# A change to a kernel

A Trainium2 kernel in raw Bass for eight cores. Each change is traced through the code before it is run; then its result is given, and at the end why.

## The inputs

From the reference program:

~~~python
kernel_name = 'mk_sandwich_d1_jaxref_1024_dc8a4d'
def setup_inputs(seed: int = 0):
    np.random.seed(seed)
    _w = jnp.asarray
    def _L0_attn_setup():
        import jax, jax.numpy as jnp
        import numpy as np
        D_MODEL = 1024
        N_HEAD = 16
        SEQ = 2048
        BATCH = 2
        key = jax.random.key(seed)
        x = jax.random.normal(key, (BATCH, SEQ, D_MODEL), dtype=jnp.float32)
        return {'x': x}
    _L0_attn_in = _L0_attn_setup()
    def _L0_ffn_setup():
        import jax, jax.numpy as jnp
        import numpy as np
        def _binarize(w):
            alpha = jax.lax.stop_gradient(jnp.mean(jnp.abs(w), axis=1, keepdims=True))
            bw = alpha * jnp.sign(w)
            return w + jax.lax.stop_gradient(bw - w)
        key = jax.random.key(seed)
        k1, k2, k3, k4, k5 = jax.random.split(key, 5)
        D, H = (1024, 4096)
        x = jax.random.normal(k1, (64, 196, D), dtype=jnp.float32)
        w1 = jax.random.normal(k2, (H, D), dtype=jnp.float32) * 0.02
        b1 = jax.random.normal(k3, (H,), dtype=jnp.float32) * 0.02
        w2 = jax.random.normal(k4, (D, H), dtype=jnp.float32) * 0.02
        b2 = jax.random.normal(k5, (D,), dtype=jnp.float32) * 0.02
        return {'x': x, 'w1': w1, 'b1': b1, 'w2': w2, 'b2': b2}
    _L0_ffn_in = _L0_ffn_setup()
    _d = {
        "L0_attn_x": _L0_attn_in["x"],
        "L0_ffn_w1": _L0_ffn_in["w1"],
        "L0_ffn_b1": _L0_ffn_in["b1"],
        "L0_ffn_w2": _L0_ffn_in["w2"],
        "L0_ffn_b2": _L0_ffn_in["b2"],
    }
    _x0 = _d["L0_attn_x"]
    _d["L0_attn_x"] = jax.random.normal(jax.random.fold_in(jax.random.key(seed), 1), (8, 4096, 1024), dtype=_x0.dtype)
    del _x0
    return _d
~~~

## The kernel

This version passes the check below.

~~~python
import numpy as np
import concourse.bass as bass
import concourse.mybir as mybir
from concourse import bass_utils as _bass_utils
from concourse.bass_utils import run_bass_kernel_spmd
if not getattr(_bass_utils, "_ldw_patch", False):
    _orig_run_command = _bass_utils.run_command
    def _run_command_ldw(argv, **kwargs):
        try:
            argv = ["--enable-ldw-opt=true" if a == "--enable-ldw-opt=false"
                    else a for a in argv]
        except TypeError:
            pass
        return _orig_run_command(argv, **kwargs)
    _bass_utils.run_command = _run_command_ldw
    _bass_utils._ldw_patch = True
F32 = mybir.dt.float32
BF16 = mybir.dt.bfloat16
SIGN = mybir.dt.float8e4
U8 = mybir.dt.uint8
AF = mybir.ActivationFunctionType
ALU = mybir.AluOpType
AX = mybir.AxisListType
P = 128
D = 1024
H = 16
HD = 64
HFF = 4096
EPS = 1e-5
S = 4096
NW = S // 512
KCN = S // 128
NP = H // 2
VW = 130
SHIFT = 56.0
NB = 4
NX = 4
STAGE = (20, 20, 22, 22, 24, 24, 26, 60)
LOAD_AT, LOAD, AHEAD, GATE = 12.0, 2.8, 9.0, 2.2
def plan():
    steps, first = [], []
    for w in range(NW):
        first.append(len(steps))
        for p in range(NP):
            for kc in range(4 * (w + 1)):
                steps.append((w, p, kc, max(0, P * (kc - 4 * w))))
    NS = len(steps)
    first.append(NS)
    order = []
    pe, act, dve, pool = 0.0, 0.0, 0.0, 0.0
    table = "exp"
    tiles = [("ln1", n) for n in range(8)]
    for w in range(NW):
        tiles += [("st", 4 * w + t) for t in range(4)]
        if w + 2 < NW:
            tiles += [("ln1", 4 * (w + 2) + t) for t in range(4)]
    stage_of = {t: 0 for t in tiles}
    ready = {t: 0.0 for t in tiles}
    loaded = {t: 7.0 + 3.0 * i for i, t in enumerate(tiles[:4])}
    xn_free = [0.0] * 4
    normed = [None] * NW
    t2_done = [None] * NW
    t1_done = [None] * NW
    steps_done = {}
    exp_done, mask_done, masks, sc_at = {}, {}, [], 0
    signed, turned, sign_done = 0, 0, {}
    w1_done, w2_done = None, None
    raw2_done = 0.0
    banks, uses, held = [0.0, 0.0], [0, 0], None
    piece = 0
    evac, gelu_done, gelu_next, half_done = {}, {}, 0, 0.0
    lnq, acc = [], {}
    def vector(at, cost):
        nonlocal dve
        dve = max(dve, at) + cost - 0.08
        return dve
    def power(at):
        nonlocal pool
        pool = max(pool, at) + 0.8
        return pool + 0.1
    def bank():
        return sum(uses) % 2 if held is None else 1 - held
    def spot(s):
        return s < NS and steps[s][2] >= 4 * steps[s][0] - 1
    def try_tiles():
        nonlocal pe, xn_free
        open_ = [i for i, t in enumerate(tiles) if stage_of[t] < 4][:4]
        for i in open_:
            t = tiles[i]
            kind, n = t
            w = n // 4
            st = stage_of[t]
            if i >= 4 and t not in loaded:
                if tiles[i - 4] not in steps_done:
                    break
                loaded[t] = steps_done[tiles[i - 4]] + (12.0 if pe < 150 else 6.0)
            if kind == "ln1":
                if w >= 2 and sc_at < first[w - 1] + (first[w] - first[w - 1]) * (n % 4 + 1) // 6:
                    continue
            elif normed[w] is None:
                continue
            if ready[t] > pe + 0.1:
                continue
            if st == 0:
                at = loaded[t] if kind == "ln1" else normed[w] + 0.1
                if at > pe + 0.1 or dve > pe + 0.5 or (w >= 2 and spot(sc_at)):
                    continue
                order.append(("ln1s", n) if kind == "ln1" else ("ystat", w, n % 4))
                ready[t] = power(vector(at, 1.75) + 0.1)
                stage_of[t] = 1
                return True
            if st == 1 and kind == "st":
                if loaded[t] > pe or dve > pe + 0.5 or (w >= 2 and spot(sc_at)):
                    continue
                order.append(("x1", w, n % 4))
                ready[t] = power(vector(ready[t], 3.1) + 0.1)
                stage_of[t] = 2
                return True
            if st in (1, 2):
                if i >= 8 and (stage_of[tiles[i - 4]] < 4 or xn_free[i % 4] > pe) or dve > pe + 0.5:
                    continue
                order.append(("ln1a", n) if kind == "ln1" else ("xn2", w, n % 4))
                ready[t] = vector(ready[t], 0.82) + 0.2
                stage_of[t] = 3
                return True
            b = bank()
            if banks[b] > pe or (i and stage_of[tiles[i - 1]] < 4):
                continue
            if kind == "st" and w >= 2 and piece < 128 * (w - 2) + 64:
                continue
            if kind == "st" and w == 1 and turned < 64:
                continue
            order.append(("t1", n) if kind == "ln1" else ("t2", w, n % 4))
            pe = max(pe, ready[t]) + 0.55
            uses[b] += 1
            banks[b] = vector(pe + 0.2, 0.7) + 0.1
            stage_of[t] = 4
            steps_done[t] = pe + 1.0
            xn_free[i % 4] = pe if kind == "st" else 1e9
            if kind == "ln1" and n % 4 == 3:
                xn_free = [pe + 8.0] * 4
            if n % 4 == 3:
                (t1_done if kind == "ln1" else t2_done)[w] = banks[b]
            return True
        return False
    def try_prep():
        nonlocal pe, act, dve, signed, turned, w1_done, w2_done
        if turned < signed:
            i = turned
            b = bank()
            if sign_done[i] <= pe and banks[b] <= pe:
                order.append(("w1b", i) if i < 32 else ("w2t", (i - 32) // 4, (i - 32) % 4))
                pe += 0.55
                uses[b] += 1
                banks[b] = vector(pe + 0.2, 0.7) + 0.1
                turned += 1
                if i == 31:
                    w1_done = pe + 1.0
                if i == 63:
                    w2_done = pe + 1.0
                return True
        i = signed
        if i < 64:
            if (turned >= i - 3 and LOAD_AT + LOAD * (i + 1) <= pe and act <= pe + GATE
                    and (i % 2 or dve <= pe + 1.2)):
                order.append(("w1a", i) if i < 32 else ("w2a", (i - 32) // 4, i % 4))
                act = max(act, pe) + (1.95 if i % 2 else 0.92)
                sign_done[i] = act + 0.1
                if i % 2 == 0:
                    sign_done[i] = max(sign_done[i], vector(pe, 1.21) + 0.1)
                signed += 1
                return True
        return False
    def kept(s):
        if s < 0:
            return True
        w, p, kc, c0 = steps[s]
        return w == 0 or kc < 4 * w + 3 or all(stage_of[("st", 4 * w - 4 + t)] >= 2 for t in range(4))
    def late(s):
        total = 0
        for w in range(NW - 1):
            a = first[w + 1] + STAGE[w]
            b = first[w + 2] + STAGE[w + 1]
            total += 128 * min(max(s - a, 0), b - a) // (b - a)
        return total
    def try_piece():
        nonlocal pe, piece, held, gelu_next
        if piece >= 128 * NW:
            return False
        w, i = piece // 128, piece % 128
        if i < 64:
            hc, half = i // 2, i % 2
            if half == 0:
                if t2_done[w] is None or t2_done[w] > pe or w1_done is None or w1_done > pe:
                    return False
                if w and hc < 8 and acc.get((w - 1, hc // 2), 1e9) > pe + 1.0:
                    return False
                b = bank()
                if banks[b] > pe:
                    return False
                if hc >= 8 and gelu_done.get((w, (hc - 8) // 4), 1e9) > pe + 1.0:
                    return False
                held = b
                uses[b] += 1
            order.append(("f1", w, hc, half))
            pe += 0.864
            if half:
                b, held = held, None
                banks[b] = vector(pe + 0.2, 0.81) + 0.1
                evac[(w, hc)] = banks[b]
        else:
            u, j = (i - 64) // 8, i % 8
            if gelu_done.get((w, j), 1e9) > pe:
                return False
            if j == 0:
                b = bank()
                if banks[b] > pe or w2_done is None:
                    return False
                held = b
                uses[b] += 1
            order.append(("f2", w, u // 2, u % 2, j))
            pe += 0.864
            if j == 7:
                b, held = held, None
                banks[b] = vector(pe + 0.2, 0.7) + 0.1
                vector(banks[b], 0.7)
                if u % 2:
                    lnq.append([0, w, u // 2, banks[b] + 0.6])
        piece += 1
        return True
    def try_gelu():
        nonlocal act, table, gelu_next
        w, b = gelu_next // 4, gelu_next % 4
        if w >= NW or evac.get((w, 8 * b + 7), 1e9) > pe + 0.2 or (w == 0 and w2_done is None and b >= 2):
            return False
        order.append(("gelu", w, b))
        act = max(act, pe) + (1.3 if table == "exp" else 0.0)
        table = "gelu"
        for i in range(2):
            act += 1.9
            gelu_done[(w, 2 * b + i)] = act + 0.1
        gelu_next += 1
        return True
    def try_last():
        if not lnq or lnq[0][3] > pe + 0.2 or dve > pe + 0.5:
            return False
        st, w, t, at = lnq[0]
        if st == 0:
            order.append(("ln3", w, t))
            lnq[0] = [1, w, t, power(vector(at, 1.75) + 0.1)]
        else:
            order.append(("fin", w, t))
            acc[(w, t)] = vector(at, 1.1) + 7.0
            lnq.pop(0)
        return True
    def put_mask(force):
        if masks and (force or exp_done[masks[0]] < pe + 0.3):
            s = masks.pop(0)
            order.append(("mask", s))
            mask_done[s] = vector(exp_done[s] + 0.1, 0.3) + 0.1
            return True
        return False
    av_at, norm_done = 0, 0.0
    def value(s, more=False):
        nonlocal pe, norm_done
        w, p, kc, c0 = steps[s]
        while s in masks:
            put_mask(True)
        order.append(("av", s))
        pe = max(pe, exp_done[s] + 0.1, mask_done.get(s, 0.0))
        if kc == 0:
            pe = max(pe, norm_done)
        pe += 0.03 * 2 * (4 - c0 // P) + (0.0 if more else 0.1)
        if kc == 4 * w + 3:
            order.append(("norm", w, p))
            norm_done = vector(pe + 0.2, 0.95) + 0.1
            if p == NP - 1:
                normed[w] = norm_done
    def step(s, more=False):
        nonlocal pe, act, table
        w, p, kc, c0 = steps[s]
        if s >= 2:
            pe = max(pe, exp_done[s - 2] + 0.1)
        order.append(("sc", s))
        pe += 0.216 * (512 - c0) / 512 + (0.0 if more else 0.1)
        act = max(act, pe + 0.25) + (1.3 if table != "exp" else 0.0)
        table = "exp"
        act += 0.1 + 0.82 * (512 - c0) / 512
        exp_done[s] = act
        if kc >= 4 * w:
            masks.append(s)
    while sc_at < NS or av_at < NS or piece < 128 * NW or lnq or try_last():
        while try_gelu() or put_mask(False):
            pass
        if try_last():
            continue
        if try_tiles() or try_prep():
            continue
        s = sc_at
        behind = piece < late(s)
        can = (s < NS and t1_done[steps[s][0]] is not None and t1_done[steps[s][0]] + 0.1 <= pe
               and (s < 2 or exp_done[s - 2] <= pe + 0.1) and kept(s - 2)
               and (s < first[1] or w2_done is not None or act <= pe + AHEAD))
        if behind and try_piece():
            continue
        if can:
            step(s)
            sc_at += 1
            two = (s >= 2 and s + 1 < NS and exp_done[s - 1] <= pe + 0.2 and kept(s - 1)
                   and t1_done[steps[s + 1][0]] is not None and t1_done[steps[s + 1][0]] + 0.1 <= pe)
            if two:
                step(s + 1, True)
                sc_at += 1
            if s >= 2:
                value(s - 2)
                av_at = s - 1
            if two:
                value(s - 1, True)
                av_at = s
            continue
        if s == NS and av_at < NS and exp_done[av_at] <= pe + 0.1:
            value(av_at)
            av_at += 1
            continue
        if try_piece():
            continue
        pe += 0.05
    return steps, order, tiles
def build_program():
    nc = bass.Bass("TRN2", target_bir_lowering=False)
    x_in = nc.dram_tensor("x_in", [KCN, P, D], F32, kind="ExternalInput").ap()
    w1_in = nc.dram_tensor("w1_in", [32, P, D], F32, kind="ExternalInput").ap()
    b1_in = nc.dram_tensor("b1_in", [P, 32], F32, kind="ExternalInput").ap()
    w2_in = nc.dram_tensor("w2_in", [8, P, HFF], F32, kind="ExternalInput").ap()
    b2_in = nc.dram_tensor("b2_in", [1, D], F32, kind="ExternalInput").ap()
    out_t = nc.dram_tensor("out", [KCN, P, D], F32, kind="ExternalOutput").ap()
    scr_a = nc.dram_tensor("scr_a", [1, D], F32, kind="Internal").ap()
    scr_k = nc.dram_tensor("scr_k", [NP, P, S], BF16, kind="Internal").ap()
    scr_v = nc.dram_tensor("scr_v", [NP, P, KCN, VW], BF16, kind="Internal").ap()
    def sb(name, shape, dtype):
        return nc.alloc_sbuf_tensor(name, shape, dtype).ap()
    ident = sb("ident", [P, P], BF16)
    tril01 = sb("tril01", [P, P], BF16)
    b2b = sb("b2b", [P, D], F32)
    stat = sb("stat", [P, 232], F32)
    taken = [0]
    def col(n):
        taken[0] += n
        return stat[:, taken[0] - n:taken[0]]
    mhalf, alpha1, b1_sb, a2p, alpha2, nby = col(1), col(32), col(32), col(32), col(8), col(KCN)
    bn = col(12)
    mv1, ve1, rs1 = [col(2) for _ in range(4)], [col(1) for _ in range(4)], [col(1) for _ in range(4)]
    mvy, vey, rsy = [col(2) for _ in range(4)], [col(1) for _ in range(4)], [col(1) for _ in range(4)]
    mv2, ve2, rs2 = [col(2) for _ in range(4)], [col(1) for _ in range(4)], [col(1) for _ in range(4)]
    mv3, ve3, rs3 = [col(2) for _ in range(4)], [col(1) for _ in range(4)], [col(1) for _ in range(4)]
    nb3 = [col(1) for _ in range(4)]
    rden = col(8).rearrange("p (h q) -> p h q", h=2)
    w1r = sb("w1r", [P, 32, 8, P], SIGN)
    w2r = sb("w2r", [P, 32, D], SIGN)
    al2b = sb("al2b", [P, D], F32)
    kt = [sb(f"kt{i}", [P, 512], BF16) for i in range(NB)]
    vt = [sb(f"vt{i}", [P, 4, VW], BF16) for i in range(NB)]
    kq = [sb(f"kq{i}", [P, NP, 512], BF16) for i in range(2)]
    PT = [sb(f"PT{i}", [P, 2, 512], BF16) for i in range(3)]
    xn2f = [sb(f"xn2f{i}", [P, 8, 512], BF16) for i in range(2)]
    y_win = sb("y_win", [P, 4, D], F32)
    xr = [sb(f"xr{i}", [P, D], F32) for i in range(NX)]
    xn = sb("xn", [P, NP, 4, VW], BF16)
    gh = nc.alloc_sbuf_tensor("gh", [P, 49152], U8)
    gbase = nc.lookup_mloc(gh).addr
    def at(name, shape, dtype, off):
        return nc.alloc_sbuf_tensor_at(name, shape, dtype, offset=gbase + off).ap()
    g = at("g", [P, 32, 512], BF16, 0)
    hst = at("hst", [P, 8, 512], F32, 32768)
    o2 = [at(f"o2_{t}", [P, D], F32, 32768 + 4096 * t) for t in range(4)]
    sw = [xn2f[1][:, 2 * i:2 * i + 2, :].rearrange("p a q -> p (a q)") for i in range(4)]
    w2raw = [at(f"w2raw{i}", [P, D], F32, 16384 + 4096 * i) for i in range(4)]
    v0 = at("v0", [P, NP, 4, VW], BF16, 0)
    w1raw = [at(f"w1raw{i}", [P, D], F32, 32768 + 4096 * i) for i in range(4)]
    ps_s = [nc.alloc_psum_tensor(f"ps_s{i}", [P, 2, 512], F32).ap() for i in range(2)]
    ps_av = nc.alloc_psum_tensor("ps_av", [P, 2, 512], F32).ap()
    ps_f = [nc.alloc_psum_tensor(f"ps_f{i}", [P, 512], F32).ap() for i in range(2)]
    ps_fb = [ps_f[i].bitcast(BF16) for i in range(2)]
    av_sum = bass.AP(ps_av.tensor, 0, [[1024, P], [512 + HD, 2], [66, 4]])
    av_val = bass.AP(ps_av.tensor, 1, [[1024, P], [512 - 1, 2], [66, 4], [1, HD]])
    steps, order, tiles = plan()
    TILE = {t: i for i, t in enumerate(tiles)}
    NS = len(steps)
    PLACE = {ev: i for i, ev in enumerate(order)}
    USE, uses, held = {}, [0, 0], None
    for ev in order:
        if (ev[0] in ("t1", "t2", "w1b", "w2t") or (ev[0] == "f1" and ev[3] == 0)
                or (ev[0] == "f2" and ev[4] == 0)):
            b = sum(uses) % 2 if held is None else 1 - held
            USE[ev] = (b, uses[b])
            uses[b] += 1
            if ev[0] in ("f1", "f2"):
                held = b
        elif (ev[0] == "f1" and ev[3] == 1) or (ev[0] == "f2" and ev[4] == 7):
            held = None
    def drained(eng, *events):
        for b in range(2):
            last = max([USE[ev][1] + 1 for ev in events if USE[ev][0] == b], default=0)
            if last:
                eng.wait_ge(s_free[b], last)
    VN, KN, VLAST, KLAST = {}, {}, {}, {}
    vlist, klist = [], []
    for w in range(1, NW):
        for p in range(NP):
            for c in range(w + 1):
                VN[(w, p, c)] = len(vlist)
                vlist.append((w, p, c))
                if c < w:
                    KN[(w, p, c)] = len(klist)
                    klist.append((w, p, c))
    for s, (w, p, kc, c0) in enumerate(steps):
        if w:
            VLAST[VN[(w, p, kc // 4)]] = s
        if kc < 4 * w:
            KLAST[KN[(w, p, kc // 4)]] = s
    PAIR_END = {(w, p): s for s, (w, p, kc, c0) in enumerate(steps) if kc == 4 * w + 3}
    MASKN, n = {}, 0
    for ev in order:
        if ev[0] == "mask":
            n += 1
            MASKN[ev[1]] = n
    sem = nc.alloc_semaphore
    s_cst = sem("s_cst")
    s_b1 = sem("s_b1")
    s_b2 = sem("s_b2")
    s_dv = sem("s_dv")
    s_sc = sem("s_sc")
    s_exp = sem("s_exp")
    s_mask = sem("s_mask")
    s_av = sem("s_av")
    s_norm = sem("s_norm")
    s_full = [sem(f"s_full{i}") for i in range(2)]
    s_free = [sem(f"s_free{i}") for i in range(2)]
    s_v = [sem(f"s_v{i}") for i in range(NB)]
    s_k = [sem(f"s_k{i}") for i in range(NB)]
    s_xr = [sem(f"s_xr{i}") for i in range(NX)]
    s_vwin0 = sem("s_vwin0")
    s_ve1 = sem("s_ve1")
    s_rs1 = sem("s_rs1")
    s_xn = sem("s_xn")
    s_vst = sem("s_vst")
    s_kst = sem("s_kst")
    s_vey = sem("s_vey")
    s_rsy = sem("s_rsy")
    s_x1 = sem("s_x1")
    s_x1st = [sem(f"s_x1st{t}") for t in range(4)]
    s_ve2 = sem("s_ve2")
    s_rs2 = sem("s_rs2")
    s_xn2 = sem("s_xn2")
    s_gel = sem("s_gel")
    s_ve3 = sem("s_ve3")
    s_rs3 = sem("s_rs3")
    s_fin = sem("s_fin")
    s_acc = [sem(f"s_acc{t}") for t in range(4)]
    s_w1d = [sem(f"s_w1d{i}") for i in range(4)]
    s_w1s = sem("s_w1s")
    s_w1r = sem("s_w1r")
    s_w2d = [sem(f"s_w2d{i}") for i in range(4)]
    s_w2s = sem("s_w2s")
    s_w2r = sem("s_w2r")
    s_w1a = sem("s_w1a")
    s_w2a = sem("s_w2a")
    s_al2 = sem("s_al2")
    s_al2st = sem("s_al2st")
    s_al2b = sem("s_al2b")
    with nc.Block() as block:
        @block.tensor
        def pe_program(pe):
            pe.wait_ge(s_cst, 7)
            for ev in order:
                name = ev[0]
                if name == "sc":
                    s = ev[1]
                    w, p, kc, c0 = steps[s]
                    pair = NP * w + p
                    if kc == 0 and p == 0:
                        drained(pe, *[("t1", 4 * w + t) for t in range(4)])
                    query = kq[w % 2][:, p, :]
                    if kc < 4 * w:
                        n = KN[(w, p, kc // 4)]
                        if kc % 4 == 0:
                            pe.wait_ge(s_k[n % NB], 16 * (n // NB + 1))
                        keys = kt[n % NB]
                    else:
                        keys = query
                    for h in range(2):
                        mm = pe.matmul(ps_s[s % 2][:, h, c0:512],
                                       keys[64 * h:64 * h + 64, P * (kc % 4):P * (kc % 4 + 1)],
                                       query[64 * h:64 * h + 64, c0:512],
                                       start=True, stop=True)
                        if h == 0 and s >= 2:
                            mm._wait_ge(s_exp, s - 1)
                    mm.then_inc(s_sc, 1)
                elif name == "av":
                    s = ev[1]
                    w, p, kc, c0 = steps[s]
                    pair = NP * w + p
                    if w == 0:
                        values = v0[:, p, kc, :]
                    else:
                        n = VN[(w, p, kc // 4)]
                        values = vt[n % NB][:, kc % 4, :]
                        if kc % 4 == 0:
                            pe.wait_ge(s_v[n % NB], 16 * (n // NB + 1))
                    if kc == 0 and pair >= 1:
                        pe.wait_ge(s_norm, pair)
                    if kc >= 4 * w:
                        pe.wait_ge(s_mask, MASKN[s])
                    first = True
                    for h in range(2):
                        for qb in range(c0 // P, 4):
                            mm = pe.matmul(ps_av[:, h, 66 * qb:66 * qb + 65],
                                           PT[s % 3][:, h, P * qb:P * (qb + 1)],
                                           values[:, 65 * h:65 * h + 65],
                                           start=(kc == 0 and qb == 0), stop=(kc == 4 * w + qb),
                                           skip_group_check=True)
                            if first:
                                mm._wait_ge(s_exp, s + 1)
                                first = False
                    mm.then_inc(s_av, 1)
                elif name == "t1":
                    tc = ev[1]
                    b, u = USE[ev]
                    pe.wait_ge(s_xn, tc + 1)
                    rows = (v0 if tc < 4 else xn)[:, :, tc % 4, :]
                    for a in range(NP):
                        tr = pe.transpose(ps_fb[b][:, P * a:P * (a + 1)], rows[:, a, 1:P + 1], ident)
                        if a == 0 and u:
                            tr._wait_ge(s_free[b], u)
                    tr.then_inc(s_full[b], 1)
                elif name == "t2":
                    w, t = ev[1:]
                    b, u = USE[ev]
                    n = 4 * w + t
                    pe.wait_ge(s_xn2, n + 1)
                    for a in range(8):
                        tr = pe.transpose(ps_fb[b][:, P * a:P * (a + 1)],
                                          xn[:, a, t, 1:P + 1], ident)
                        if a == 0 and u:
                            tr._wait_ge(s_free[b], u)
                    tr.then_inc(s_full[b], 1)
                elif name == "f1":
                    w, hc, half = ev[1:]
                    b, u = USE[("f1", w, hc, 0)]
                    if half == 0:
                        if hc == 0:
                            drained(pe, *[("t2", w, t) for t in range(4)])
                        if w == 0:
                            drained(pe, ("w1b", hc))
                    for c in range(4 * half, 4 * half + 4):
                        mm = pe.matmul(ps_f[b], w1r[:, hc, c, :],
                                       xn2f[w % 2][:, c, :], start=(c == 0), stop=(c == 7))
                        if c == 0 and u:
                            mm._wait_ge(s_free[b], u)
                    if half:
                        mm.then_inc(s_full[b], 1)
                elif name == "f2":
                    w, t, dh, j = ev[1:]
                    b, u = USE[("f2", w, t, dh, 0)]
                    if t == 0 and dh == 0:
                        pe.wait_ge(s_gel, 8 * w + j + 1)
                        if w == 0 and j == 0:
                            drained(pe, *[("w2t", dc, i) for dc in range(8) for i in range(4)])
                    for k in range(4 * j, 4 * j + 4):
                        mm = pe.matmul(ps_f[b], g[:, k, P * t:P * (t + 1)],
                                       w2r[:, k, 512 * dh:512 * (dh + 1)],
                                       start=(k == 0), stop=(k == 31))
                        if k == 0 and u:
                            mm._wait_ge(s_free[b], u)
                    if j == 7:
                        mm.then_inc(s_full[b], 1)
                elif name == "w1b":
                    hc = ev[1]
                    b, u = USE[ev]
                    pe.wait_ge(s_w1s, hc + 1)
                    for a in range(8):
                        tr = pe.transpose(ps_fb[b][:, P * a:P * (a + 1)],
                                          sw[hc % 4][:, P * a:P * (a + 1)], ident)
                        if a == 0 and u:
                            tr._wait_ge(s_free[b], u)
                    tr.then_inc(s_full[b], 1)
                elif name == "w2t":
                    dc, i = ev[1:]
                    b, u = USE[ev]
                    pe.wait_ge(s_w2s, 4 * dc + i + 1)
                    for a in range(8):
                        tr = pe.transpose(ps_fb[b][:, P * a:P * (a + 1)],
                                          sw[i][:, P * a:P * (a + 1)], ident)
                        if a == 0 and u:
                            tr._wait_ge(s_free[b], u)
                    tr.then_inc(s_full[b], 1)
        @block.scalar
        def act_program(act):
            for ev in order:
                name = ev[0]
                if name == "sc":
                    s = ev[1]
                    c0 = steps[s][3]
                    exp = act.activation(PT[s % 3][:, :, c0:512], ps_s[s % 2][:, :, c0:512], AF.Exp,
                                         bias=-SHIFT, scale=0.125).then_inc(s_exp, 1)
                    if s >= 3 and PLACE[("av", s - 3)] > PLACE[ev]:
                        exp._wait_ge(s_av, s - 2)
                    else:
                        exp._wait_ge(s_sc, s + 1)
                elif name == "gelu":
                    w, b = ev[1:]
                    if w == 0 and b == 0:
                        act.wait_ge(s_vwin0, 16)
                    if w == 0 and b == 2:
                        drained(act, *[("w2t", 7, i) for i in range(4)])
                        act.wait_ge(s_w2r, 16)
                    drained(act, *[("f1", w, 8 * b + i, 0) for i in range(8)])
                    for i in range(2):
                        act.activation(g[:, 8 * b + 4 * i:8 * b + 4 * i + 4, :].rearrange("p a q -> p (a q)"),
                                       hst[:, 4 * i:4 * i + 4, :].rearrange("p a q -> p (a q)"),
                                       AF.Gelu).then_inc(s_gel, 1)
                elif name == "w1a":
                    hc = ev[1]
                    if hc >= 4:
                        b, u = USE[("w1b", hc - 4)]
                        act.wait_ge(s_full[b], u + 1)
                    act.wait_ge(s_w1d[hc % 4], 16 * (hc // 4 + 1))
                    if hc % 2:
                        act.activation(sw[hc % 4], w1raw[hc % 4], AF.Abs,
                                       accum_out=alpha1[:, hc:hc + 1]).then_inc(s_w1a, 1)
                        act.wait_ge(s_w1a, hc // 2 + 1)
                    act.activation(sw[hc % 4], w1raw[hc % 4], AF.Sign).then_inc(s_w1s, 1)
                elif name == "w2a":
                    dc, q = ev[1:]
                    n = 4 * dc + q
                    b, u = USE[("w2t", dc - 1, q) if dc else ("w1b", 28 + q)]
                    act.wait_ge(s_full[b], u + 1)
                    act.wait_ge(s_w2d[n % 4], 16 * (n // 4 + 1))
                    if n % 2:
                        act.activation(sw[q], w2raw[n % 4], AF.Abs,
                                       accum_out=a2p[:, n:n + 1]).then_inc(s_w2a, 1)
                        act.wait_ge(s_w2a, n // 2 + 1)
                    act.activation(sw[q], w2raw[n % 4], AF.Sign).then_inc(s_w2s, 1)
        @block.vector
        def dve_program(dve):
            own, O2_DONE = [0], {}
            def mark(inst):
                own[0] += 1
                inst.then_inc(s_dv, 1)
                return own[0]
            def mean_and_variance(src, mv, ve, s_out):
                for hf in range(2):
                    k = mark(dve.bn_stats(bn[:, 6 * hf:6 * hf + 6], src[:, 512 * hf:512 * (hf + 1)]))
                k = mark(dve.bn_aggr(mv, bn)._wait_ge(s_dv, k))
                dve.tensor_scalar_add(ve, mv[:, 1:2], EPS)._wait_ge(s_dv, k).then_inc(s_out, 1)
            def x_is_loaded(i):
                dve.wait_ge(s_xr[i % NX], 16 * (i // NX + 1))
            def xn_is_free(i):
                if i >= 8:
                    kind, n = tiles[i - 4]
                    if kind == "ln1":
                        dve.wait_ge(s_vst, 16 * (n // 4))
                    b, u = USE[("t1", n) if kind == "ln1" else ("t2", n // 4, n % 4)]
                    dve.wait_ge(s_full[b], u + 1)
            for ev in order:
                name = ev[0]
                if name == "mask":
                    s = ev[1]
                    c0 = steps[s][3]
                    blk = PT[s % 3][:, :, c0:c0 + P]
                    dve.tensor_mul(blk, blk, tril01.unsqueeze(1).to_broadcast([P, 2, P])
                                   )._wait_ge(s_exp, s + 1).then_inc(s_mask, 1)
                elif name == "norm":
                    w, p = ev[1:]
                    k = mark(dve.reciprocal(rden, av_sum
                                            )._wait_ge(s_av, PAIR_END[(w, p)] + 1))
                    dve.tensor_mul(y_win[:, :, P * p:P * (p + 1)].rearrange("p q (h c) -> p h q c", h=2),
                                   av_val,
                                   rden.unsqueeze(3).to_broadcast([P, 2, 4, HD])
                                   )._wait_ge(s_dv, k).then_inc(s_norm, 1)
                elif name == "ln1s":
                    tc = ev[1]
                    i = TILE[("ln1", tc)]
                    x_is_loaded(i)
                    mean_and_variance(xr[i % NX], mv1[tc % 4], ve1[tc % 4], s_ve1)
                elif name == "ln1a":
                    tc = ev[1]
                    i = TILE[("ln1", tc)]
                    xn_is_free(i)
                    rows = (v0 if tc < 4 else xn)[:, :, tc % 4, :]
                    dve.tensor_scalar(out=rows[:, :, 1:P + 1],
                                      in0=xr[i % NX].rearrange("p (a c) -> p a c", c=P),
                                      scalar1=mv1[tc % 4][:, 0:1], scalar2=rs1[tc % 4],
                                      op0=ALU.subtract, op1=ALU.mult
                                      )._wait_ge(s_rs1, tc + 1).then_inc(s_xn, 1)
                elif name == "t1":
                    tc = ev[1]
                    b, u = USE[ev]
                    w = tc // 4
                    if tc % 4 == 0 and w >= 2:
                        dve.wait_ge(s_kst, 16 * (w - 1))
                        dve.wait_ge(s_sc, PAIR_END[(w - 2, NP - 1)] + 1)
                    dve.tensor_copy(kq[w % 2][:, :, P * (tc % 4):P * (tc % 4 + 1)],
                                    ps_fb[b].rearrange("p (a q) -> p a q", q=P)
                                    )._wait_ge(s_full[b], u + 1).then_inc(s_free[b], 1)
                elif name == "ystat":
                    w, t = ev[1:]
                    n = 4 * w + t
                    if t == 0:
                        dve.wait_ge(s_norm, NP * (w + 1))
                    mean_and_variance(y_win[:, t, :], mvy[t], vey[t], s_vey)
                elif name == "x1":
                    w, t = ev[1:]
                    n = 4 * w + t
                    i = TILE[("st", n)]
                    x_is_loaded(i)
                    dve.scalar_tensor_tensor(out=nby[:, n:n + 1], in0=mvy[t][:, 0:1], scalar=-1.0,
                                             in1=rsy[t], op0=ALU.mult, op1=ALU.mult
                                             )._wait_ge(s_rsy, n + 1)
                    dve.scalar_tensor_tensor(out=xr[i % NX], in0=y_win[:, t, :], scalar=rsy[t],
                                             in1=xr[i % NX], op0=ALU.mult, op1=ALU.add
                                             ).then_inc(s_x1, 1)
                    dve.wait_ge(s_x1, n + 1)
                    mean_and_variance(xr[i % NX], mv2[t], ve2[t], s_ve2)
                elif name == "xn2":
                    w, t = ev[1:]
                    n = 4 * w + t
                    i = TILE[("st", n)]
                    xn_is_free(i)
                    dve.tensor_scalar(out=xn[:, :, t, 1:P + 1],
                                      in0=xr[i % NX].rearrange("p (a c) -> p a c", c=P),
                                      scalar1=mv2[t][:, 0:1], scalar2=rs2[t],
                                      op0=ALU.subtract, op1=ALU.mult
                                      )._wait_ge(s_rs2, n + 1).then_inc(s_xn2, 1)
                elif name == "t2":
                    w, t = ev[1:]
                    b, u = USE[ev]
                    dve.tensor_copy(xn2f[w % 2][:, :, P * t:P * (t + 1)],
                                    ps_fb[b].rearrange("p (a q) -> p a q", q=P)
                                    )._wait_ge(s_full[b], u + 1).then_inc(s_free[b], 1)
                elif name == "f1" and ev[3] == 1:
                    w, hc = ev[1], ev[2]
                    b, u = USE[("f1", w, hc, 0)]
                    if hc >= 8 and hc % 4 == 0:
                        dve.wait_ge(s_gel, 8 * w + (hc - 8) // 4 + 1)
                    if hc == 0 and w == 0:
                        dve.wait_ge(s_b1, 16)
                        dve.wait_ge(s_w1s, 32)
                        dve.wait_ge(s_w1a, 16)
                        dve.wait_ge(s_w1r, 16)
                        k = mark(dve.tensor_scalar_mul(alpha1, alpha1, 1.0 / D))
                        dve.wait_ge(s_dv, k)
                    if hc < 8 and hc % 2 == 0 and w:
                        dve.wait_ge(s_acc[hc // 2], 16 * w)
                    dve.tensor_scalar(out=hst[:, hc % 8, :], in0=ps_f[b],
                                      scalar1=alpha1[:, hc:hc + 1], scalar2=b1_sb[:, hc:hc + 1],
                                      op0=ALU.mult, op1=ALU.add
                                      )._wait_ge(s_full[b], u + 1).then_inc(s_free[b], 1)
                elif name == "f2" and ev[4] == 7:
                    w, t, dh = ev[1:4]
                    b, u = USE[("f2", w, t, dh, 0)]
                    if w == 0 and t == 0 and dh == 0:
                        dve.wait_ge(s_b2, 16)
                        dve.wait_ge(s_al2b, 16)
                    half = o2[t][:, 512 * dh:512 * (dh + 1)]
                    dve.tensor_mul(half, ps_f[b], al2b[:, 512 * dh:512 * (dh + 1)]
                                   )._wait_ge(s_full[b], u + 1).then_inc(s_free[b], 1)
                    O2_DONE[(w, t, dh)] = mark(
                        dve.tensor_add(half, half, b2b[:, 512 * dh:512 * (dh + 1)])._wait_ge(s_free[b], u + 1))
                elif name == "ln3":
                    w, t = ev[1:]
                    dve.wait_ge(s_dv, O2_DONE[(w, t, 1)])
                    mean_and_variance(o2[t], mv3[t], ve3[t], s_ve3)
                elif name == "fin":
                    w, t = ev[1:]
                    n = 4 * w + t
                    k = mark(dve.scalar_tensor_tensor(out=nb3[t], in0=mv3[t][:, 0:1], scalar=rs3[t],
                                                      in1=nby[:, n:n + 1], op0=ALU.mult,
                                                      op1=ALU.subtract)._wait_ge(s_rs3, n + 1))
                    dve.tensor_scalar(out=o2[t], in0=o2[t], scalar1=rs3[t], scalar2=nb3[t],
                                      op0=ALU.mult, op1=ALU.subtract
                                      )._wait_ge(s_dv, k).then_inc(s_fin, 1)
                elif name == "w1b":
                    hc = ev[1]
                    b, u = USE[ev]
                    dve.tensor_copy(w1r[:, hc, :, :].rearrange("p c q -> p (c q)"), ps_fb[b], saturate=False
                                    )._wait_ge(s_full[b], u + 1).then_inc(s_free[b], 1)
                elif name == "w1a" and ev[1] % 2 == 0:
                    hc = ev[1]
                    dve.tensor_reduce(alpha1[:, hc:hc + 1], w1raw[hc % 4], axis=AX.X, op=ALU.add,
                                      apply_absolute_value=True
                                      )._wait_ge(s_w1d[hc % 4], 16 * (hc // 4 + 1)
                                                 ).then_inc(s_w1r, 1)
                elif name == "w2a" and ev[2] % 2 == 0:
                    dc, q = ev[1:]
                    n = 4 * dc + q
                    dve.tensor_reduce(a2p[:, n:n + 1], w2raw[n % 4], axis=AX.X, op=ALU.add,
                                      apply_absolute_value=True
                                      )._wait_ge(s_w2d[n % 4], 16 * (n // 4 + 1)).then_inc(s_w2r, 1)
                elif name == "w2t":
                    dc, i = ev[1:]
                    b, u = USE[ev]
                    dve.tensor_copy(w2r[:, 8 * i:8 * i + 8, P * dc:P * (dc + 1)],
                                    ps_fb[b].rearrange("p (a q) -> p a q", q=P), saturate=False
                                    )._wait_ge(s_full[b], u + 1).then_inc(s_free[b], 1)
                    if (dc, i) == (7, 3):
                        dve.wait_ge(s_w2a, 16)
                        k = mark(dve.tensor_reduce(alpha2, a2p.rearrange("p (d q) -> p d q", q=4), axis=AX.X,
                                                   op=ALU.add)._wait_ge(s_w2r, 16))
                        dve.tensor_scalar_mul(alpha2, alpha2, 1.0 / HFF)._wait_ge(s_dv, k).then_inc(s_al2, 1)
        @block.gpsimd
        def pool_program(pool):
            pool.memset(xn[:, :, :, 0:VW:VW - 1], 1.0).then_inc(s_cst, 1)
            pool.memset(ident, 0.0).then_inc(s_cst, 1)
            pool.affine_select(out=ident, in_=ident, compare_op=ALU.not_equal, fill=1.0,
                               base=0, pattern=[[-1, P]], channel_multiplier=1
                               )._wait_ge(s_cst, 2).then_inc(s_cst, 1)
            pool.memset(tril01, 1.0).then_inc(s_cst, 1)
            pool.affine_select(out=tril01, in_=tril01, compare_op=ALU.is_ge, fill=0.0,
                               base=0, pattern=[[1, P]], channel_multiplier=-1
                               )._wait_ge(s_cst, 4).then_inc(s_cst, 1)
            pool.memset(mhalf, -0.5).then_inc(s_cst, 1)
            pool.memset(v0[:, :, :, 0:VW:VW - 1], 1.0).then_inc(s_cst, 1)
            pool.wait_ge(s_cst, 7)
            def load_w1raw(hc):
                pool.dma_start(out=w1raw[hc % 4], in_=w1_in[hc]).then_inc(s_w1d[hc % 4], 16)
            def load_w2raw(n):
                pool.dma_start(out=w2raw[n % 4], in_=w2_in[n // 4][:, D * (n % 4):D * (n % 4 + 1)]
                               ).then_inc(s_w2d[n % 4], 16)
            for hc in range(4):
                load_w1raw(hc)
            for ev in order:
                name = ev[0]
                if name == "ln1s":
                    tc = ev[1]
                    pool.tensor_tensor(out=rs1[tc % 4], in0=ve1[tc % 4], in1=mhalf, op=ALU.pow
                                       )._wait_ge(s_ve1, tc + 1).then_inc(s_rs1, 1)
                elif name == "ystat":
                    w, t = ev[1:]
                    n = 4 * w + t
                    pool.tensor_tensor(out=rsy[t], in0=vey[t], in1=mhalf, op=ALU.pow
                                       )._wait_ge(s_vey, n + 1).then_inc(s_rsy, 1)
                elif name == "x1":
                    w, t = ev[1:]
                    n = 4 * w + t
                    pool.tensor_tensor(out=rs2[t], in0=ve2[t], in1=mhalf, op=ALU.pow
                                       )._wait_ge(s_ve2, n + 1).then_inc(s_rs2, 1)
                elif name == "ln3":
                    w, t = ev[1:]
                    n = 4 * w + t
                    pool.tensor_tensor(out=rs3[t], in0=ve3[t], in1=mhalf, op=ALU.pow
                                       )._wait_ge(s_ve3, n + 1).then_inc(s_rs3, 1)
                elif name == "fin":
                    w, t = ev[1:]
                    n = 4 * w + t
                    pool.wait_ge(s_x1st[t], 16 * (w + 1))
                    pool.wait_ge(s_fin, n + 1)
                    pool.dma_start(out=out_t[n], in_=o2[t], accum_op=ALU.add).then_inc(s_acc[t], 16)
                elif name == "w1a":
                    hc = ev[1]
                    if 1 <= hc < 29:
                        pool.wait_ge(s_w1s, hc)
                        pool.wait_ge(s_w1r, (hc + 1) // 2)
                        load_w1raw(hc + 3)
                    if hc >= 28:
                        load_w2raw(hc - 28)
                elif name == "w2a":
                    n = 4 * ev[1] + ev[2]
                    if 1 <= n < 29:
                        pool.wait_ge(s_w2s, n)
                        pool.wait_ge(s_w2r, (n + 1) // 2)
                        load_w2raw(n + 3)
            for t in range(4):
                pool.wait_ge(s_acc[t], 16 * NW)
            for t in range(4):
                pool.wait_ge(s_x1st[t], 16 * NW)
        @block.sync
        def sp_program(sp):
            wanted, rows = [], [0]
            def load_v(n):
                if n < len(vlist):
                    wanted.append(n)
                while wanted and rows[0] >= 4 * vlist[wanted[0]][2] + 4:
                    n = wanted.pop(0)
                    w, p, c = vlist[n]
                    if p == 0 and c == 0:
                        sp.wait_ge(s_vwin0, 16)
                    if p == 0 and c == w:
                        sp.wait_ge(s_vst, 16 * w)
                    sp.dma_start(out=vt[n % NB], in_=scr_v[p, :, 4 * c:4 * c + 4, :]
                                 ).then_inc(s_v[n % NB], 16)
            def load_k(n):
                if n < len(klist):
                    w, p, c = klist[n]
                    if p == 0 and c == w - 1:
                        sp.wait_ge(s_kst, 16 * w)
                    sp.dma_start(out=kt[n % NB], in_=scr_k[p, :, 512 * c:512 * (c + 1)]
                                 ).then_inc(s_k[n % NB], 16)
            def load_x(i):
                if i < len(tiles):
                    sp.dma_start(out=xr[i % NX], in_=x_in[tiles[i][1]]).then_inc(s_xr[i % NX], 16)
            def stored_x(n):
                i = TILE[("st", n)] + NX
                if i < len(tiles):
                    sp.wait_ge(s_xn2, n + 1)
                    sp.wait_ge(s_x1st[n % 4], 16 * (n // 4 + 1))
                    load_x(i)
            for i in range(NX):
                load_x(i)
            sp.dma_start(out=b1_sb, in_=b1_in).then_inc(s_b1, 16)
            sp.dma_start(out=b2b, in_=b2_in.to_broadcast([P, D])).then_inc(s_b2, 16)
            for n in range(NB):
                load_v(n)
            for ev in order:
                name = ev[0]
                if name == "sc":
                    s = ev[1]
                    w, p, kc, c0 = steps[s]
                    if kc < 4 * w and kc % 4 == 3:
                        n = KN[(w, p, kc // 4)]
                        if n + NB < len(klist):
                            sp.wait_ge(s_sc, s + 1)
                            load_k(n + NB)
                    if (w, p, kc) == (0, NP - 1, 0):
                        for n in range(NB):
                            load_k(n)
                elif name == "av":
                    s = ev[1]
                    w, p, kc, c0 = steps[s]
                    if w and kc % 4 == 3:
                        n = VN[(w, p, kc // 4)]
                        if n + NB < len(vlist):
                            sp.wait_ge(s_av, s + 1)
                            load_v(n + NB)
                elif name == "ln1a":
                    tc = ev[1]
                    i = TILE[("ln1", tc)]
                    sp.wait_ge(s_xn, tc + 1)
                    if tc == 3:
                        sp.wait_ge(s_cst, 7)
                        sp.dma_start(out=scr_v[:, :, 0:4, :].rearrange("a p t c -> p a (t c)"),
                                     in_=v0.rearrange("p a t c -> p a (t c)")).then_inc(s_vwin0, 16)
                    elif tc % 4 == 3:
                        sp.dma_start(out=scr_v[:, :, tc - 3:tc + 1, :].rearrange("a p t c -> p a (t c)"),
                                     in_=xn.rearrange("p a t c -> p a (t c)")).then_inc(s_vst, 16)
                    load_x(i + NX)
                    rows[0] = tc + 1
                    load_v(len(vlist))
                elif name == "t1":
                    tc, w = ev[1], ev[1] // 4
                    if tc % 4 == 3 and w + 1 < NW:
                        drained(sp, *[("t1", 4 * w + t) for t in range(4)])
                        sp.dma_start(out=scr_k[:, :, 512 * w:512 * (w + 1)].rearrange("a p q -> p a q"),
                                     in_=kq[w % 2]).then_inc(s_kst, 16)
                    if tc % 4 == 0 and w >= 2:
                        stored_x(4 * w - 5)
                elif name == "x1":
                    n = 4 * ev[1] + ev[2]
                    sp.wait_ge(s_x1, n + 1)
                    sp.dma_start(out=out_t[n], in_=xr[TILE[("st", n)] % NX]).then_inc(s_x1st[n % 4], 16)
                elif name == "t2" and ev[2]:
                    stored_x(4 * ev[1] + ev[2] - 1)
                elif name == "ystat" and ev[1:] == (NW - 1, 0):
                    stored_x(4 * NW - 5)
                elif name == "w2t" and ev[1:] == (7, 3):
                    sp.wait_ge(s_al2, 1)
                    sp.dma_start(out=scr_a.rearrange("o (c p) -> p (o c)", p=P), in_=alpha2,
                                 allow_slow_non_contiguous=True).then_inc(s_al2st, 16)
                elif name == "f2" and ev[1:] == (0, 0, 0, 0):
                    sp.wait_ge(s_al2st, 16)
                    sp.dma_start(out=al2b, in_=scr_a.to_broadcast([P, D])).then_inc(s_al2b, 16)
    return nc
def kernel(L0_attn_x, L0_ffn_w1, L0_ffn_b1, L0_ffn_w2, L0_ffn_b2):
    x = np.ascontiguousarray(np.asarray(L0_attn_x, dtype=np.float32))
    w1 = np.ascontiguousarray(np.asarray(L0_ffn_w1, dtype=np.float32)).reshape(32, P, D)
    b1 = np.ascontiguousarray(np.asarray(L0_ffn_b1, dtype=np.float32).reshape(32, P).T)
    w2 = np.ascontiguousarray(np.asarray(L0_ffn_w2, dtype=np.float32)).reshape(8, P, HFF)
    b2 = np.ascontiguousarray(np.asarray(L0_ffn_b2, dtype=np.float32)).reshape(1, D)
    nc = build_program()
    in_maps = [{"x_in": np.ascontiguousarray(x[b].reshape(S // P, P, D)),
                "w1_in": w1, "b1_in": b1, "w2_in": w2, "b2_in": b2}
               for b in range(8)]
    res = run_bass_kernel_spmd(nc, in_maps, core_ids=list(range(8)))
    return np.stack([np.asarray(r["out"]).reshape(S, D) for r in res.results],
                    axis=0)
~~~

## The check

Each version is built for the chip and then run in the instruction-level simulator with its race detector on. The run must end, and the outputs must be finite and agree with the reference within bounds. A version can fail by a data race, a semaphore race, a deadlock, NaN or inf, wrong values, a read of memory that it has not written, or a refusal by the build. The simulator fills memory that was never written with NaN and refuses most reads of bytes that still belong to an earlier tile. The race detector takes semaphore waits and drains, with what follows from them, as order. Queue order serves between TensorE's matmuls and transposes, except in the row-tile case below; on another engine it does not order a compute instruction's write after an earlier compute instruction's read, whatever the distance. It also counts as data races, when nothing orders them, two engines on one PSUM bank and 32-partition quadrant, reads included; two matmuls from different row tiles of one tiling mode into one bank and quadrant; and two Pool instructions in which different Q7 cores both read or both write the same 16 partitions, the cores being counted from each operand's start partition. A wait on an engine's compute instruction covers its earlier compute instructions. Most reads of SBUF or PSUM bytes last written under another tensor's name are refused, padding included.

## Change 1, to the kernel above

~~~diff
--- before.py
+++ after.py
@@ -444,7 +444,7 @@
     s_rs1 = sem("s_rs1")
     s_xn = sem("s_xn")
     s_vst = sem("s_vst")
-    s_kst = sem("s_kst")
+    s_kst = [sem(f"s_kst{i}") for i in range(2)]
     s_vey = sem("s_vey")
     s_rsy = sem("s_rsy")
     s_x1 = sem("s_x1")
@@ -698,7 +698,7 @@
                     b, u = USE[ev]
                     w = tc // 4
                     if tc % 4 == 0 and w >= 2:
-                        dve.wait_ge(s_kst, 16 * (w - 1))
+                        dve.wait_ge(s_kst[w % 2], 16 * (w // 2))
                         dve.wait_ge(s_sc, PAIR_END[(w - 2, NP - 1)] + 1)
                     dve.tensor_copy(kq[w % 2][:, :, P * (tc % 4):P * (tc % 4 + 1)],
                                     ps_fb[b].rearrange("p (a q) -> p a q", q=P)
@@ -893,7 +893,7 @@
                 if n < len(klist):
                     w, p, c = klist[n]
                     if p == 0 and c == w - 1:
-                        sp.wait_ge(s_kst, 16 * w)
+                        sp.wait_ge(s_kst[c % 2], 16 * (c // 2 + 1))
                     sp.dma_start(out=kt[n % NB], in_=scr_k[p, :, 512 * c:512 * (c + 1)]
                                  ).then_inc(s_k[n % NB], 16)
             def load_x(i):
@@ -905,14 +905,18 @@
                     sp.wait_ge(s_xn2, n + 1)
                     sp.wait_ge(s_x1st[n % 4], 16 * (n // 4 + 1))
                     load_x(i)
+            first_values = 1 + max(PLACE[("sc", PAIR_END[(0, NP - 1)] - 3)], PLACE[("ln1a", 7)])
             for i in range(NX):
                 load_x(i)
             sp.dma_start(out=b1_sb, in_=b1_in).then_inc(s_b1, 16)
             sp.dma_start(out=b2b, in_=b2_in.to_broadcast([P, D])).then_inc(s_b2, 16)
             for n in range(NB):
                 load_v(n)
-            for ev in order:
+            for place, ev in enumerate(order):
                 name = ev[0]
+                if place == first_values:
+                    rows[0] = 8
+                    load_v(len(vlist))
                 if name == "sc":
                     s = ev[1]
                     w, p, kc, c0 = steps[s]
@@ -944,14 +948,15 @@
                         sp.dma_start(out=scr_v[:, :, tc - 3:tc + 1, :].rearrange("a p t c -> p a (t c)"),
                                      in_=xn.rearrange("p a t c -> p a (t c)")).then_inc(s_vst, 16)
                     load_x(i + NX)
-                    rows[0] = tc + 1
-                    load_v(len(vlist))
+                    if tc >= 8:
+                        rows[0] = tc + 1
+                        load_v(len(vlist))
                 elif name == "t1":
                     tc, w = ev[1], ev[1] // 4
                     if tc % 4 == 3 and w + 1 < NW:
                         drained(sp, *[("t1", 4 * w + t) for t in range(4)])
                         sp.dma_start(out=scr_k[:, :, 512 * w:512 * (w + 1)].rearrange("a p q -> p a q"),
-                                     in_=kq[w % 2]).then_inc(s_kst, 16)
+                                     in_=kq[w % 2]).then_inc(s_kst[w % 2], 16)
                     if tc % 4 == 0 and w >= 2:
                         stored_x(4 * w - 5)
                 elif name == "x1":
~~~

### Trace

1. The diff, hunk by hunk.
- `s_kst` becomes two semaphores, `s_kst0` and `s_kst1`.
- The DVE wait before overwriting `kq[w % 2]` is now `s_kst[w % 2] >= 16*(w//2)`.
- The wait in `load_k` is now `s_kst[c % 2] >= 16*(c//2+1)`.
- SP gets `first_values`, a position in `order`. When the loop reaches it, SP sets `rows[0] = 8` and drains the `wanted` V loads.
- In SP's `ln1a`, `rows` and the drain now run only for `tc >= 8`.
- The K store increments `s_kst[w % 2]`.
Buffers touched: `kq`, `kt`, `vt`, `scr_k`, `scr_v`. No tile, shape or PSUM bank changes.

2. Are all uses of `s_kst` converted? The listing names it at its allocation, the DVE `t1` wait, the `load_k` wait and the K store. All four are in the diff, so no list is left where a semaphore is expected. One extra semaphore leaves the total under the 256 that the Trainium skill gives per NeuronCore, of which some are reserved.

3. Store counts. The store runs for `tc % 4 == 3 and w + 1 < NW`, so w = 0..6. Semaphore 0 takes w = 0, 2, 4, 6 and reaches 16, 32, 48, 64. Semaphore 1 takes w = 1, 3, 5 and reaches 16, 32, 48.

4. Does the DVE wait cover the right store? At w=2 it waits for semaphore 0 >= 16, which is store 0, the last reader of `kq[0]` through DMA. At w=3 it is semaphore 1 >= 16, store 1. At w=4, semaphore 0 >= 32, store 2. At w=7, semaphore 1 >= 48, store 5. Each names store w-2 exactly. The other wait, on `s_sc` for `PAIR_END[(w - 2, NP - 1)] + 1`, still covers PE's reads.

5. Does the `load_k` wait cover the right store? It runs at p == 0, c == w-1. At w=1, c=0 needs semaphore 0 >= 16. At w=2, c=1 needs semaphore 1 >= 16. At w=4, c=3 needs semaphore 1 >= 32. At w=7, c=6 needs semaphore 0 >= 64, its final value. Loads with c < w-1 come later on SP than the wait that an earlier window made for that c, since `klist` runs by w. Those older rows of `scr_k` are therefore ordered too.

6. Could one threshold be met by increments of two stores in flight? The Trainium skill warns that two DMAs sharing a semaphore may fill each other's count. Store w and store w-2 share one. SP issues store w only after `drained(sp, ...)` on the four `t1` copies of w. The first of those copies follows the DVE wait for store w-2 in full. So store w-2 has landed before store w is issued. Adjacent stores, such as 0 and 1, may overlap, but they now use different semaphores. No threshold has two candidate completions.

7. Could SP's wait for store c come after store c+2 has been issued, giving a late wait? For c=1, the load (2,0,1) is `klist` index 9 (8 entries for w=1, then (2,0,0), (2,0,1)). It is issued when index 5 has been scored, inside window 1. Store 3 needs `ln1` 12..15, which `try_tiles` admits only once `sc_at` passes into window 2. Thus the wait precedes store 3 on SP. In any case store 1 is ordered before store 3 by step 6.

8. `first_values`. `PAIR_END[(0, 7)]` is 31, since window 0 has 8 pairs of 4 steps, so the key is `("sc", 28)`, that is (0,7,0). `step` appends such tuples, so the lookup is valid. The other key, `("ln1a", 7)`, exists. The result is the place just after the later of the two. Further events follow, so the loop reaches it once.

9. The first V loads by hand. The initial `load_v(0..3)` with `rows` = 0 only appends (1,0,0), (1,0,1), (1,1,0), (1,1,1): the test `0 >= 4` on the first of them fails. `ln1a` 3 and 7 now leave them queued. At `first_values`, `rows` = 8 admits c=0 and c=1, so all four go out, into `vt[0..3]` with `s_v` at 16 each, in list order.
Before (1,0,0) SP waits `s_vwin0 >= 16`; before (1,0,1) it waits `s_vst >= 16`. Both stores are issued in `ln1a` 3 and 7, earlier on SP. Each read of `scr_v` is therefore of written rows, after completion.

10. Could PE need a V load before SP can issue it? The first window-1 `av` is step 32. `step` for it needs `t1_done[1]`, so `ln1a` 7 is already in the order, and step 28 precedes step 32. Hence `first_values` precedes every window-1 `av` event, and SP reaches it without waiting on that `av`. Later refills `load_v(n + NB)` wait `s_av` after the right step, with the first four already issued. No loop forms.

11. Could SP block somewhere before `first_values` on work that needs V? Before it, SP waits on `s_xn`, on `drained` copies of `t1`, on `s_kst` for store 0 at `sc` 28, and on `s_cst`. Store 0 is issued at `t1` 3, before `sc` 28, because window-0 steps need `t1_done[0]`. None of these needs window-1 values.
Could `x1`, `t2` or `stored_x` events come in between? `st` tiles need `normed[0]`, set at `norm` (0,7), after `av` 31. That comes after step 28, and `ln1a` 7 is not held back by them in a way that makes V necessary.

12. Does the later `rows[0] = 8` shrink an already larger value? `ln1s` 8 needs `sc_at >= first[1] + ...`, with `first[1]` = 32. By then step 28 and `ln1a` 7 are behind, so `ln1a` 8 comes after `first_values`. From tc=8 on, the drain is as before: (2,0,2) waits for rows 12, set after tc=11, whose store is issued in that same `ln1a` event before `load_v`.

13. Did the removed early waits order anything else? At `ln1a` 3 and 7 SP used to wait for `s_vwin0` and `s_vst` before later DMAs. The overwriters have their own waits. ACT's first Gelu waits `s_vwin0` before writing `g` over `v0`. DVE's `xn_is_free` waits `s_vst >= 16` for tile 8, whose predecessor is `ln1` 4, before overwriting `xn`. `load_x(i + NX)` depends on the `s_xn` wait, which stays ahead of it and covers the readers of that `xr` slot.
The 16-wait on `s_vst` cannot be met by store 2: the window-2 `ln1a` writes follow DVE's `s_vst` waits, and store 2 follows `s_xn` for those writes.

14. Weighing. The thresholds match the store counts, each semaphore has one store outstanding, and the deferred V loads stay ahead of their first consumer and behind their producers. The riskiest new access is the batch of four V loads at `first_values`; it is closed by `s_vwin0 >= 16`, by `s_vst >= 16` and by window 1 requiring `t1` 7. For `kq`, the closing line is `dve.wait_ge(s_kst[w % 2], 16 * (w // 2))`. The forecast is a pass.

Verdict before the run: it passes the check (chance of passing: 94 in 100).

### Result

The version passed the check. It also gave the right result on a Trainium2 chip.

## Why change 1 passed

A near version failed with a semaphore race:

~~~text
SemaphoreRace: SP (I-20957) waits for semaphore $130 s_kst >= 16, which can be met by SP (I-20944) (incremented it to 16) and also by SP (I-20956) (incremented it to 32): on hardware the wait may pass after either.
~~~

From that version to this one:

~~~diff
--- before.py
+++ after.py
@@ -445,5 +445,5 @@
     s_xn = sem("s_xn")
     s_vst = sem("s_vst")
-    s_kst = sem("s_kst")
+    s_kst = [sem(f"s_kst{i}") for i in range(2)]
     s_vey = sem("s_vey")
     s_rsy = sem("s_rsy")
@@ -699,5 +699,5 @@
                     w = tc // 4
                     if tc % 4 == 0 and w >= 2:
-                        dve.wait_ge(s_kst, 16 * (w - 1))
+                        dve.wait_ge(s_kst[w % 2], 16 * (w // 2))
                         dve.wait_ge(s_sc, PAIR_END[(w - 2, NP - 1)] + 1)
                     dve.tensor_copy(kq[w % 2][:, :, P * (tc % 4):P * (tc % 4 + 1)],
@@ -894,5 +894,5 @@
                     w, p, c = klist[n]
                     if p == 0 and c == w - 1:
-                        sp.wait_ge(s_kst, 16 * w)
+                        sp.wait_ge(s_kst[c % 2], 16 * (c // 2 + 1))
                     sp.dma_start(out=kt[n % NB], in_=scr_k[p, :, 512 * c:512 * (c + 1)]
                                  ).then_inc(s_k[n % NB], 16)
@@ -957,5 +957,5 @@
                         drained(sp, *[("t1", 4 * w + t) for t in range(4)])
                         sp.dma_start(out=scr_k[:, :, 512 * w:512 * (w + 1)].rearrange("a p q -> p a q"),
-                                     in_=kq[w % 2]).then_inc(s_kst, 16)
+                                     in_=kq[w % 2]).then_inc(s_kst[w % 2], 16)
                     if tc % 4 == 0 and w >= 2:
                         stored_x(4 * w - 5)
~~~

The change could most easily have broken at the first K loads. The near version kept one `s_kst`, so `load_k` for (1,0,0) waited for `s_kst >= 16`. The message names two SP instructions that can supply it: I-20944, taking it to 16, and I-20956, taking it to 32. Only the K stores increment `s_kst`, so these are K stores 0 and 1. SP waits for 16 on it only in `load_k(0)`, which is therefore I-20957.

Deferring the V loads removed SP's `s_vst` wait at `("ln1a", 7)`. In the kernel before the change, that wait stood between the two K stores, because tile 7 opens only after `("t1", 3)`. It waits for a V store issued after K store 0, and likely the detector took it to cover that store too. The Trainium skill's DMA page denies FIFO completion per issuing engine. By the two diffs, the kernel before the change and the near version differ only in the deferral: the first passed and the second failed. How the detector credited that wait is inferred.

Now `.then_inc(s_kst[w % 2], 16)` and `sp.wait_ge(s_kst[c % 2], 16 * (c // 2 + 1))` put stores 0 and 1 on different semaphores. Stores 0 and 2 share one, but DVE's `s_kst[w % 2], 16 * (w // 2)` wait precedes the copies that `drained` requires before store 2. The deciding rule is the message's, and the DMA page agrees: two DMAs in flight must not share a semaphore when a wait on it counts the earlier one but not the later, and the later one's increment is ordered neither after that wait nor after the increments which that wait counts.

The trace in hindsight. Step 6 decided it: stores 0 and 1 may overlap but use different semaphores, and same-parity stores are ordered through DVE and `drained`.

Step 13 asked what else the removed waits ordered, and did not mention that `s_vst` at `("ln1a", 7)` lay between K stores 0 and 1; step 6 covers the consequence. Step 11's closing clause about `ln1a` 7 was asserted loosely rather than traced.

The simulator pass settles its doubt about a deadlock in the simulator; the chip run separately gave the right result.

To carry over. When a change moves or removes a wait on an issuing queue, look for DMAs that the wait incidentally kept apart. If two of them increment one semaphore, check that every threshold still has a single possible completion.
